# A change to a kernel

A Trainium2 kernel in raw Bass. Each change is traced through the code before it is run; then its result is given, and at the end why.

## The inputs

From the reference program:

~~~python
kernel_name = 'mk_conv_attn_hybrid_d2_conv_nchw128_r4_257eec'
~~~

The reference program's inputs, by name, type and shape:

~~~text
x: float32 [8, 32, 16, 16]
L0_conv_lin1_w: float32 [32, 32]
L0_conv_lin1_b: float32 [32]
L0_conv_dw_w: float32 [32, 1, 3, 3]
L0_conv_dw_b: float32 [32]
L0_conv_fc_in_w: float32 [32, 32]
L0_conv_mam_in_w: float32 [2, 32, 65]
L0_conv_mam_conv_w: float32 [2, 48, 4]
L0_conv_mam_conv_b: float32 [2, 48]
L0_conv_mam_dt_bias: float32 [2, 1]
L0_conv_mam_A_log: float32 [2, 1]
L0_conv_mam_D: float32 [2, 1]
L0_conv_mam_norm_w: float32 [2, 16]
L0_conv_mam_out_w: float32 [2, 16, 32]
L0_conv_fc_out_w: float32 [32, 32]
L0_conv_bn_g: float32 [32]
L0_conv_bn_b: float32 [32]
L0_conv_conv4_w: float32 [32, 32]
L0_conv_conv4_b: float32 [32]
L1_attn_W_Q: float32 [32, 32]
L1_attn_W_K: float32 [32, 32]
L1_attn_W_V: float32 [32, 32]
L1_ffn_router_w: float32 [32, 8]
L1_ffn_router_b: float32 [8]
L1_ffn_expert_w: float32 [8, 32, 32]
L1_ffn_expert_b: float32 [8, 32]
~~~

## The kernel

This version passes the check below. Parts that the changes do not touch are left out, as marked.

~~~python
from contextlib import ExitStack
import concourse.bass as bass
from concourse import mybir
F32 = mybir.dt.float32
BF16 = mybir.dt.bfloat16
ALU = mybir.AluOpType
ACT = mybir.ActivationFunctionType
AX_X = mybir.AxisListType.X
P = 128
B, C, H, W = 8, 32, 16, 16
L = H * W
BQ = P // C
BH = B // BQ
Q = 128
NC = L // Q
NBLK = BH * NC
N = BH * L
DIRS = 2
DI = 16
TAPS1 = 4
FOLDED = 1
PAD = TAPS1 - 1
HP, WP = H + 2, W + 2
E = 8
EPS = 1e-5
MASKED = -1.0e30
PACKS = {
# ... lines 28 to 37 left out
def columns(pack):
    at, out = 0, {}
    for name, width in PACKS[pack]:
        out[name] = (at, at + width)
        at += width
    return out, at
def program(nc, x_in, pa_in, pb_in, pc_in, pd_in, out):
    ctx = ExitStack()
    with ctx:
        def sb(name, shape, dt=F32):
            return ctx.enter_context(nc.sbuf_tensor(name, shape, dt))
        def sem(name):
            return ctx.enter_context(nc.semaphore(name))
        packs = {}
        tiles = {}
        for pack in PACKS:
            where, width = columns(pack)
            tiles[pack] = sb(pack, [P, width])
            for name, (a, b) in where.items():
                packs[name] = tiles[pack][:, a:b]
        x4 = sb("x4", [P, N])
        warm = sb("warm", [P, 512], BF16)
        o1p = sb("o1p", [P, BH, HP, WP])
# ... lines 61 to 121 left out
        nmax = sb("nmax", [P, B, NC])
        nmax_hi = sb("nmax_hi", [P, B, NC], BF16)
        nmax_lo = sb("nmax_lo", [P, B, NC], BF16)
        lden = sb("lden", [P, BH, L])
        rden = sb("rden", [P, BH, L])
        o_n = sb("o_n", [P, BH, L])
        probt = data1[:, :, :, :].rearrange("p g q t -> p (g q t)")[:, 0:B * 384].rearrange("p (b t) -> p b t", b=B)
        t2 = sb("t2", [P, BH, L])
        cen2 = sb("cen2", [P, BH, L])
        c2sq = sb("c2sq", [P, BH, L])
        l2 = sb("l2", [P, BH, L])
        l2r = sb("l2r", [P, BH, L])
        h2 = sb("h2", [P, BH, L])
        top1 = sb("top1", [P, BH, NC * BQ])
        gap = sb("gap", [P, BH, NC * BQ, E])
        gexp = sb("gexp", [P, BH, NC * BQ, E])
        rank1 = sb("rank1", [P, BH, NC * BQ, E])
        best1 = sb("best1", [P, BH, NC * BQ])
        pick1 = sb("pick1", [P, BH, NC * BQ, E])
        rest = sb("rest", [P, BH, NC * BQ, E])
        diff = sb("diff", [P, BH, NC * BQ])
        is2 = sb("is2", [P, BH, NC * BQ, E])
        rank2 = sb("rank2", [P, BH, NC * BQ, E])
        best2 = sb("best2", [P, BH, NC * BQ])
        pick2 = sb("pick2", [P, BH, NC * BQ, E])
        p2 = sb("p2", [P, BH, NC * BQ])
        psum2 = sb("psum2", [P, BH, NC * BQ])
        w1 = sb("w1", [P, BH, NC * BQ])
        either = sb("either", [P, BH, NC * BQ, E])
        wexp = sb("wexp", [P, BH, NC * BQ, E])
        wtok = sb("wtok", [P, BH, NC * BQ, E])
        wtt = sb("wtt", [NC * BQ * E, BH, P])
        mix = lmat[:, :, :].rearrange("p g c -> p (g c)").rearrange("p (k e q c) -> p k e q c", k=NBLK, q=BQ, e=E)
        fin = sb("fin", [P, N])
        banks = ctx.enter_context(nc.psum_tensor("banks", [P, 8, 512], F32))
        bank = [banks[:, i, :] for i in range(8)]
        names = (
            "x_in pa_in pb_in pc_in pd_in stored warmed zeroed ones_ready eps_ready lin1_done lin1_copied "
            "diag_ready conv_part taps_done conv_summed silu_done wc_done wc_copied dt_w_ready proj_w_ready "
            "fold_w_ready dt_done proj_done tap3_ready tapped3 raw_ready centred tapped s1_ready s2_ready "
            "dt_step dt_exp_done dt_log_done dt_ready dt_dir_ready neg_a_ready a_ready da_ready "
            "da_masked cum_done pfx_ready pfxb_done cpfx_ready data1_ready dab_done scanned g_done m_ready "
            "s1t_done s1t_copied wbx_ready h_done h_copied skip_ready y_done yg_ready ysq_ready yms_done "
            "yln_ready yrs_ready yn_ready fold_done out_w_ready mq_ready o_done o_copied bn_stats_done "
            "bn_step bn_avg_done bn_var_ready bn_log bn_rs bn_scale_ready bn_shift_ready conv4_w_ready "
            "shift_done bias_ready conv4_done halved gate_ready x1_ready cen_done cen_ready csq_ready "
            "var_done l1_ready l1r_ready h1_ready q_done q_ready v_done v_copied idz_zeroed bf_ready s_done nmax_ready "
            "hi_ready lo_ready st_done prob_ready o_att_done lden_ready rden_ready o_n_ready t2_ready cen2_done cen2_ready "
            "c2sq_ready var2_done l2_ready l2r_ready h2_ready router_done top1_ready gap_ready gexp_ready rank1_ready "
            "best1_ready pick1_ready rest_ready diff_ready is2_ready rank2_ready best2_ready "
            "p2_ready psum2_ready w1_ready wexp_ready pick2_ready either_ready w_ready wt_done "
            "wt_copied e_done mix_ready last_summed mixed fin_ready".split())
        S = {n: sem(n) for n in names}
        block = ctx.enter_context(nc.Block())
        def blk_of(d, bh, step):
            return NC * bh + (step if d == 0 else NC - 1 - step)
        groups = [(d, bh, step) for d in range(DIRS) for bh in range(BH) for step in range(NC)]
        DT, CUM, HC, PB = 0, 32, 64, 192
        small = bank[7]
        dt_ps = small[:, DT:DT + 32]
        cum_ps = small[:, CUM:CUM + 32].rearrange("p (d g) -> p d g", d=DIRS)
        h_ps = small[:, HC:HC + DIRS * BH * C].rearrange("p (d b c) -> p d b c", d=DIRS, b=BH)
        pb_ps = small[:, PB:PB + BH * Q].rearrange("p (b q) -> p b q", b=BH)
        proj = [bank[i].rearrange("p (b l) -> p b l", b=BH) for i in (2, 3, 6, 1)]
        unit_bank = [bank[6], bank[1]]
        unit = [unit_bank[u % 2][:, 0:L] for u in range(DIRS * BH)]
        yms = [unit_bank[u % 2][:, L:2 * L] for u in range(DIRS * BH)]
        dab_bank = bank[0]
        G0 = 2
        t_part = lambda d, bh: unit_bank[d][:, L * bh:L * bh + L]
        g_ps = banks[:, G0:G0 + BQ, 0:Q]
        o_bank = [bank[0], bank[5]]
        e_bank = [bank[1], bank[6], bank[7], bank[2]]
        lin1_bank = [bank[0], bank[3]]
        conv_bank = [bank[1], bank[4]]
        wt_bank = [bank[4], bank[5]]
        S_BANK = [2, 3, 4, 5, 2, 3, 4, 5]
        ST_BANK = [0, 1, 6, 7, 1, 6, 7, 2]
        O_BANK = [0, 3]
        cen2_bank = bank[4]
        var2_bank = bank[5]
        router_bank = [bank[0], bank[3]]
        mixed_bank = [bank[4], bank[0], bank[3], bank[4]]
        PE_TAPS = [0, 1, 2, 3]
        DVE_TAPS = [4, 5, 6, 7, 8]
        PROJ_ORDER = [0, 2, 3, 1]
        def blocks(ap):
            return ap.rearrange("p (k q) -> p k q", q=Q)
        def half(ap, bh):
            return ap[:, L * bh:L * bh + L]
        def back(ap):
            n = ap.shape[-1]
            return ap[:, n - 1::-1] if len(ap.shape) == 2 else ap[:, :, n - 1::-1]
        def spread(ap, shape):
            names = "p a b"[:2 * len(ap.shape) - 1]
            parts = names.split()
            return ap.rearrange(f"{' '.join(parts[:-1])} ({parts[-1]} o) -> {' '.join(parts)} o", o=1).to_broadcast(shape)
        @block.sync
        def _(sp):
            sp.dma_start(x4[:, :], x_in).then_inc(S["x_in"], 16)
            sp.dma_start(tiles["pb"][:, :], pb_in).then_inc(S["pb_in"], 16)
            sp.dma_start(tiles["pc"][:, :], pc_in).then_inc(S["pc_in"], 16)
            sp.dma_start(tiles["pd"][:, :], pd_in).then_inc(S["pd_in"], 16)
            for k in range(NBLK):
                sp.wait_ge(S["fin_ready"], k + 1)
                sp.dma_start(out[:, k * Q:(k + 1) * Q], fin[:, k * Q:(k + 1) * Q]).then_inc(S["stored"], 16)
            sp.wait_ge(S["stored"], 16 * NBLK)
        @block.gpsimd
        def _(pool):
            pool.memset(o1p[:, :, :, :], 0.0).then_inc(S["zeroed"], 1)
            pool.memset(o4[:, :, :], 0.0).then_inc(S["zeroed"], 1)
            pool.memset(ones[:, :], 1.0).then_inc(S["ones_ready"], 1)
            pool.memset(ones_k[:, :], 1.0).then_inc(S["ones_ready"], 1)
            pool.wait_ge(S["pa_in"], 16)
            pool.wait_ge(S["pb_in"], 16)
            for d in range(DIRS):
                pool.tensor_scalar(skip_w[:, d, :], packs["ident"], packs["skip_d"][:, d:d + 1], None, ALU.mult)\
                    .then_inc(S["skip_ready"], 1)
            def steps(i):
                d, bh, step = groups[i]
                k = blk_of(d, bh, step)
                one = packs["ident"] if d == 0 else packs["rev"]
                pool.wait_ge(S["dt_dir_ready"], 1)
                pool.tensor_tensor(data1[:, i, :, :],
                                   one.rearrange("p (o t) -> p o t", o=1).to_broadcast([P, BQ, Q]),
                                   spread(dt_dir[:, d, BQ * k:BQ * k + BQ], [P, BQ, Q]), ALU.mult)\
                    .then_inc(S["data1_ready"], 1)
            def keep(d, bh):
                i = groups.index((d, bh, 0))
                pool.wait_ge(S["scanned"], i + 1)
                pool.wait_ge(S["s1t_copied"], BH * d + bh + 1)
                pool.tensor_tensor(wbx[:, d, bh, :, :], s1t[:, d, blk_of(d, bh, 0), :, :],
                                   spread(lmat[:, i, Q - 1::Q], [P, BQ, C]), ALU.mult).then_inc(S["wbx_ready"], 1)
            def add_tap3(s):
                pool.wait_ge(S["centred"], 3)
                pool.wait_ge(S["tap3_ready"], s)
                if s > 1:
                    pool.wait_ge(S["tapped3"], s - 1)
                pool.tensor_tensor(pre[:, 3, :, 0:L - s], tap3[:, s - 1, :, s:L], pre[:, 3, :, 0:L - s], ALU.add)\
                    .then_inc(S["tapped3"], 1)
            for i in range(5):
                steps(i)
            keep(0, 0)
            steps(5)
            add_tap3(1)
            add_tap3(2)
            keep(0, 1)
            add_tap3(3)
            steps(6)
            steps(7)
            keep(1, 0)
            keep(1, 1)
            pool.wait_ge(S["pc_in"], 16)
            pool.memset(idz[:, Q:2 * Q], 0.0).then_inc(S["idz_zeroed"], 1)
            pool.wait_ge(S["idz_zeroed"], 1)
            for k in (0, 2):
                pool.tensor_scalar(idz[:, Q * k:Q * k + Q], packs["ident"], 1.0, None, ALU.mult).then_inc(S["bf_ready"], 1)
            pool.tensor_scalar(caus[:, :], packs["causal"], 1.0, None, ALU.mult).then_inc(S["bf_ready"], 1)
            pool.wait_ge(S["x_in"], 16)
            pool.tensor_scalar(b_half[:, :], packs["conv4_b"], 0.5, None, ALU.mult).then_inc(S["halved"], 1)
            pool.tensor_scalar(x_half[:, :], x4[:, :], 0.5, None, ALU.mult).then_inc(S["halved"], 1)
        @block.scalar
        def _(act):
            act.dma_start(tiles["pa"][:, :], pa_in).then_inc(S["pa_in"], 16)
            act.preload_act_table(ACT.Silu)
            act.wait_ge(S["zeroed"], 1)
            act.wait_ge(S["pa_in"], 16)
            for bh in range(BH):
                act.wait_ge(S["lin1_done"], bh + 1)
                act.activation(o1p[:, bh, 1:H + 1, 1:W + 1],
                               lin1_bank[bh][:, 0:L].rearrange("p (h w) -> p h w", h=H),
                               ACT.Identity, bias=packs["lin1_b"]).then_inc(S["lin1_copied"], 1)
            act.wait_ge(S["wc_done"], 1)
            act.activation(wc[:, :], bank[2][:, 0:130], ACT.Copy).then_inc(S["wc_copied"], 1)
            act.wait_ge(S["zeroed"], 2)
            for bh in range(BH):
                act.wait_ge(S["conv_summed"], bh + 1)
                act.activation(o4[:, bh, PAD:PAD + L], convs[:, bh, :], ACT.Silu, bias=packs["dw_b"])\
                   .then_inc(S["silu_done"], 1)
            act.preload_act_table_set("natural_log_exp_and_others")
            act.wait_ge(S["pb_in"], 16)
            act.activation(neg_a[:, :], packs["a_log"], ACT.Exp).then_inc(S["neg_a_ready"], 1)
            def centre_tap(n):
                if n == 3:
                    act.wait_ge(S["raw_ready"], 2)
                else:
                    act.wait_ge(S["proj_done"], PROJ_ORDER.index(n) + 1)
                act.activation(pre[:, n, :, :], raw[:, 1, :, :] if n == 3 else proj[n], ACT.Copy,
                               scale=packs["tap_col"][:, TAPS1 * n + PAD:TAPS1 * n + TAPS1])\
                   .then_inc(S["centred"], 1)
            def raw_copy(n):
                act.wait_ge(S["proj_done"], PROJ_ORDER.index(n) + 1)
                act.activation(raw[:, n - 2, :, :], proj[n], ACT.Copy).then_inc(S["raw_ready"], 1)
            def other_taps(n):
                for s in range(1, TAPS1):
                    col = TAPS1 * n + PAD - s
                    act.activation(tap3[:, s - 1, :, :], raw[:, n - 2, :, :], ACT.Copy,
                                   scale=packs["tap_col"][:, col:col + 1]).then_inc(S["tap3_ready"], 1)
# ... lines 320 to 335 left out
            def silu(n):
                d, g = n // 2, n % 2
                if n == FOLDED:
                    act.wait_ge(S["proj_done"], PROJ_ORDER.index(n) + 1)
                    src = proj[n]
                else:
                    if n == 3:
                        act.wait_ge(S["tapped3"], PAD)
                    else:
                        act.wait_ge(S["tapped"], PAD * (n // 2 + 1))
                    src = pre[:, n, :, :]
                act.activation((s1, s2)[g][:, d, :, :], src, ACT.Silu, bias=packs["conv_b"][:, n:n + 1])\
                   .then_inc(S["s2_ready" if g else "s1_ready"], 1)
            def turn_copy(d, bh):
                act.wait_ge(S["s1t_done"], d + 1)
                act.activation(s1t[:, d, NC * bh:NC * bh + NC, :, :].rearrange("p k q c -> p (k q c)"), t_part(d, bh),
                               ACT.Copy).then_inc(S["s1t_copied"], 1)
            def square(u):
                d, bh = u // BH, u % BH
                act.wait_ge(S["yg_ready"], u + 1)
                act.activation(ysq[:, d, bh, :], yg[:, d, bh, :], ACT.Square).then_inc(S["ysq_ready"], 1)
            def state_copy(d, bh):
                act.wait_ge(S["h_done"], BH * d + bh + 1)
                act.activation(hst[:, d, bh, :], h_ps[:, d, bh, :], ACT.Copy).then_inc(S["h_copied"], 1)
# ... lines 360 to 373 left out
            def rms(u):
                d, bh = u // BH, u % BH
                act.wait_ge(S["yms_done"], u + 1)
                act.activation(yln[:, d, bh, :], yms[u], ACT.Ln, bias=eps[:, :]).then_inc(S["yln_ready"], 1)
                act.wait_ge(S["yln_ready"], u + 1)
                act.activation(yrs[:, d, bh, :], yln[:, d, bh, :], ACT.Exp, scale=-0.5).then_inc(S["yrs_ready"], 1)
            act.wait_ge(S["eps_ready"], 1)
            state_copy(0, 1)
            rms(0)
# ... lines 383 to 412 left out
            def value_copy(bh):
                act.wait_ge(S["v_done"], bh + 1)
                act.activation(val[:, NC * bh:NC * bh + NC, :, :].rearrange("p k q c -> p (k q c)"),
                               bank[6 + bh][:, 0:L], ACT.Copy).then_inc(S["v_copied"], 1)
            def probabilities(b):
                act.wait_ge(S["st_done"], b + 1)
                act.activation(probt[:, b, :], bank[ST_BANK[b]][:, 0:384], ACT.Exp).then_inc(S["prob_ready"], 1)
            def inverse_sums(bh):
                act.wait_ge(S["o_att_done"], bh + 1)
                act.activation(lden[:, bh, :], half(bank[O_BANK[bh]], 1), ACT.Ln).then_inc(S["lden_ready"], 1)
                act.wait_ge(S["lden_ready"], bh + 1)
                act.activation(rden[:, bh, :], lden[:, bh, :], ACT.Exp, scale=-1.0).then_inc(S["rden_ready"], 1)
            def ln2_square(bh):
                act.wait_ge(S["cen2_done"], bh + 1)
                act.activation(c2sq[:, bh, :], cen2_bank[:, 0:L], ACT.Square).then_inc(S["c2sq_ready"], 1)
            def ln2_root(bh):
                act.wait_ge(S["var2_done"], bh + 1)
                act.activation(l2[:, bh, :], var2_bank[:, 0:L], ACT.Ln, bias=eps[:, :]).then_inc(S["l2_ready"], 1)
                act.wait_ge(S["l2_ready"], bh + 1)
                act.activation(l2r[:, bh, :], l2[:, bh, :], ACT.Exp, scale=-0.5).then_inc(S["l2r_ready"], 1)
            def gap_exp(bh):
                act.wait_ge(S["gap_ready"], bh + 1)
                act.activation(gexp[:, bh, :, :], gap[:, bh, :, :], ACT.Exp).then_inc(S["gexp_ready"], 1)
            def second_exp(bh):
                act.wait_ge(S["diff_ready"], bh + 1)
                act.activation(p2[:, bh, :], diff[:, bh, :], ACT.Exp).then_inc(S["p2_ready"], 1)
            def w_copy(bh):
                act.wait_ge(S["wt_done"], bh + 1)
                act.activation(wtt[:, bh, :], wt_bank[bh][0:NC * BQ * E, 0:Q], ACT.Copy)\
                   .then_inc(S["wt_copied"], 1)
            def store_copy(k):
                act.wait_ge(S["mixed"], k + 1)
                act.activation(fin[:, k * Q:(k + 1) * Q], mixed_bank[k][:, 0:Q], ACT.Copy)\
                   .then_inc(S["fin_ready"], 1)
            value_copy(0)
            value_copy(1)
            for b in range(BQ):
                probabilities(b)
            inverse_sums(0)
            for b in range(BQ, B):
                probabilities(b)
            ln2_square(0)
            ln2_root(0)
            inverse_sums(1)
            ln2_square(1)
            gap_exp(0)
            second_exp(0)
            ln2_root(1)
            w_copy(0)
            gap_exp(1)
            second_exp(1)
            store_copy(0)
            store_copy(1)
            w_copy(1)
        @block.tensor
        def _(pe):
            def keep_warm(n, scratch=7):
                for _ in range(n):
                    pe.matmul(bank[scratch][:, :], warm[:, 0:P], warm[:, :], start=True, stop=True)
            pe.wait_ge(S["warmed"], 1)
            keep_warm(6, 7)
            pe.wait_ge(S["pa_in"], 16)
            pe.wait_ge(S["x_in"], 16)
            for bh in range(BH):
                pe.matmul(lin1_bank[bh][:, 0:L], packs["lin1"], half(x4[:, :], bh), start=True, stop=True)\
                  .then_inc(S["lin1_done"], 1)
            pe.wait_ge(S["pb_in"], 16)
            pe.matmul(bank[2][:, 0:130], packs["fc_in_t"][0:C, :], packs["mam_in"][0:C, :],
                      start=True, stop=True).then_inc(S["wc_done"], 1)
            pe.wait_ge(S["diag_ready"], len(PE_TAPS))
            for bh in range(BH):
                pe.wait_ge(S["lin1_copied"], bh + 1)
                for i, t in enumerate(PE_TAPS):
                    mm = pe.matmul(conv_bank[bh][:, 0:L], diag[:, t, :],
                                   o1p[:, bh, t // 3:t // 3 + H, t % 3:t % 3 + W],
                                   start=(i == 0), stop=(i == len(PE_TAPS) - 1))
                mm.then_inc(S["conv_part"], 1)
            pe.wait_ge(S["pc_in"], 16)
            for d in range(DIRS):
                pe.matmul(bank[6][:, P * d:P * d + P], packs["out_t"][0:C, P * d:P * d + P],
                          packs["fc_out"][0:C, :], start=True, stop=True)
            pe.matmul(bank[6][:, 2 * P:3 * P], packs["wq_t"][0:C, :], packs["wk_t"][0:C, :],
                      start=True, stop=True).then_inc(S["fold_done"], 1)
            keep_warm(2, 7)
            pe.wait_ge(S["dt_w_ready"], 1)
            for bh in range(BH):
                pe.wait_ge(S["silu_done"], bh + 1)
                for c in range(NC):
                    k = NC * bh + c
                    mm = pe.matmul(dt_ps[:, 8 * k:8 * k + 8], o4[:, bh, PAD + Q * c:PAD + Q * c + Q],
                                   dt_w[:, :, :], start=True, stop=True)
            mm.then_inc(S["dt_done"], 1)
            def project(n):
                pe.wait_ge(S["proj_w_ready"], 1)
                pe.wait_ge(S["wc_copied"], 1)
                if n == 2:
                    pe.wait_ge(S["out_w_ready"], DIRS)
                    pe.wait_ge(S["mq_ready"], 1)
                pe.matmul(proj[n], proj_w[:, n, :, :], o4[:, :, PAD:PAD + L], start=True, stop=True).then_inc(S["proj_done"], 1)
            def project_folded():
                pe.wait_ge(S["fold_w_ready"], 1)
                for k in range(TAPS1):
                    at = k if FOLDED < 2 else 2 * PAD - k
                    mm = pe.matmul(proj[FOLDED], fold_w[:, k, :, :], o4[:, :, at:at + L],
                                   start=(k == 0), stop=(k == TAPS1 - 1))
                mm.then_inc(S["proj_done"], 1)
            def decay_sums():
                pe.wait_ge(S["a_ready"], 1)
                for d in range(DIRS):
                    pe.matmul(cum_ps[:, d, :], packs["tri"][:, P * d:P * d + P],
                              a_tok[:, :].rearrange("p (k d q) -> p d k q", d=DIRS, q=BQ)[:, d, :, :],
                              start=True, stop=True).then_inc(S["cum_done"], 1)
            def transposed(d):
                pe.wait_ge(S["s1_ready"], d + 1)
                pe.wait_ge(S["raw_ready"], d + 1)
                for bh in range(BH):
                    for c in range(NC):
                        mm = pe.transpose(t_part(d, bh)[:, Q * c:Q * c + Q], s1[:, d, bh, Q * c:Q * c + Q], packs["ident"])
                mm.then_inc(S["s1t_done"], 1)
            def skipped(i):
                d, bh, step = groups[i]
                k, u = blk_of(d, bh, step), i // 2
                pe.wait_ge(S["skip_ready"], d + 1)
                pe.wait_ge(S["s1t_copied"], BH if u == 0 else BH * DIRS)
                if u >= 2:
                    pe.wait_ge(S["yln_ready"], u - 1)
                at = slice(Q * (k % NC), Q * (k % NC) + Q)
                for q in range(BQ):
                    r = slice(C * q, C * q + C)
                    pe.matmul(unit[u][r, at], skip_w[r, d, r], s1[r, d, bh, at], start=True, stop=False)
            def decays(i):
                d, bh, step = groups[i]
                k = blk_of(d, bh, step)
                if i == 0:
                    pe.wait_ge(S["da_masked"], 1)
                    pe.wait_ge(S["conv_summed"], 2)
                else:
                    pe.wait_ge(S["scanned"], i)
                for q in range(BQ):
                    col = 8 * k + 4 * d + q
                    mm = pe.transpose(dab_bank[:, Q * q:Q * q + Q],
                                      da[:, col:col + 1].to_broadcast([P, P]),
                                      packs["ident"] if d == 0 else packs["rev"])
                mm.then_inc(S["dab_done"], 1)
            def products(i):
                d, bh, step = groups[i]
                k = blk_of(d, bh, step)
                pe.wait_ge(S["s1_ready"], d + 1)
                pe.wait_ge(S["s2_ready"], d + 1)
                if i:
                    pe.wait_ge(S["m_ready"], i)
                at = slice(Q * (k % NC), Q * (k % NC) + Q)
                for q in range(BQ):
                    r = slice(C * q, C * q + DI)
                    c = s2[r, d, bh, at]
                    mm = pe.matmul(g_ps[:, q, :], s1[r, d, bh, at], c if d == 0 else back(c), start=True, stop=True)
                mm.then_inc(S["g_done"], 1)
            def prefix_rows(d):
                pe.wait_ge(S["pfx_ready"], DIRS * BH)
                if d == 1:
                    pe.wait_ge(S["cpfx_ready"], 1)
                    pe.wait_ge(S["h_copied"], BH)
                for bh in range(BH):
                    mm = pe.transpose(pb_ps[:, bh, :], pfx[:, d, bh, :, :].rearrange("p q c -> p (q c)"),
                                      packs["ident"])
                mm.then_inc(S["pfxb_done"], 1)
            def states(d, bh):
                pe.wait_ge(S["s1t_copied"], BH * d + bh + 1)
                pe.wait_ge(S["wbx_ready"], BH * d + bh + 1)
                pe.wait_ge(S["cpfx_ready"], d + 1)
                if d + bh:
                    pe.wait_ge(S["h_copied"], BH * d + bh)
                k = blk_of(d, bh, 0)
                for q in range(BQ):
                    mm = pe.matmul(h_ps[C * q:C * q + C, d, bh, :], s1t[:, d, k, q, :], wbx[:, d, bh, q, :],
                                   start=True, stop=True)
                mm.then_inc(S["h_done"], 1)
            def output_of(i, q):
                k = blk_of(*groups[i])
                return unit[i // 2][C * q:C * q + C, Q * (k % NC):Q * (k % NC) + Q]
            def output_terms(i):
                d, bh, step = groups[i]
                k = blk_of(d, bh, step)
                pe.wait_ge(S["m_ready"], i + 1)
                pe.wait_ge(S["s1t_copied"], BH * d + bh + 1)
                for q in range(BQ):
                    m = mmat[:, i, q, :]
                    mm = pe.matmul(output_of(i, q), s1t[:, d, k, q, :], m if d == 0 else back(m), start=False, stop=(step == 0))
                if step == 0:
                    mm.then_inc(S["y_done"], 1)
            def output_carry(i):
                d, bh, step = groups[i]
                pe.wait_ge(S["h_copied"], BH * d + bh + 1)
                pe.wait_ge(S["cpfx_ready"], d + 1)
                for q in range(BQ):
                    r = slice(C * q, C * q + DI)
                    mm = pe.matmul(output_of(i, q), hst[r, d, bh, :], cpfx[r, d, bh, :], start=False, stop=True)
                mm.then_inc(S["y_done"], 1)
            def outputs(i):
                output_terms(i)
                if groups[i][2] == 1:
                    output_carry(i)
            def mean_squares(u):
                d, bh = u // BH, u % BH
                pe.wait_ge(S["ysq_ready"], u + 1)
                pe.matmul(yms[u], packs["mean16"], ysq[:, d, bh, :], start=True, stop=True)\
                  .then_inc(S["yms_done"], 1)
            project(0)
            project(2)
            project(3)
            decay_sums()
            decays(0)
            project_folded()
            transposed(0)
            decays(1)
            prefix_rows(0)
            products(0)
            decays(2)
            skipped(0)
            products(1)
            outputs(0)
            states(0, 0)
            transposed(1)
            decays(3)
            products(2)
            skipped(1)
            outputs(1)
            decays(4)
            products(3)
            skipped(2)
            outputs(2)
            states(0, 1)
            decays(5)
            mean_squares(0)
            products(4)
            prefix_rows(1)
            skipped(3)
            outputs(3)
            decays(6)
            products(5)
            skipped(4)
            outputs(4)
            states(1, 0)
            decays(7)
            products(6)
            mean_squares(1)
            skipped(5)
            outputs(5)
            products(7)
            skipped(6)
            states(1, 1)
            outputs(6)
            skipped(7)
            output_terms(7)
            mean_squares(2)
            output_carry(7)
            def mixer_out(d, bh):
                pe.wait_ge(S["scanned"], 8)
                pe.wait_ge(S["m_ready"], 8)
                pe.wait_ge(S["out_w_ready"], 2)
                pe.wait_ge(S["yn_ready"], BH * d + bh + 1)
                mm = pe.matmul(o_bank[bh][:, 0:L], out_w[:, d, :], yn[:, d, bh, :], start=(d == 0), stop=(d == 1))
                if d == 1:
                    mm.then_inc(S["o_done"], 1)
# ... lines 677 to 679 left out
            mixer_out(1, 0)
            keep_warm(1, 6)
            mixer_out(1, 1)
            keep_warm(1, 6)
            pe.wait_ge(S["bn_step"], 2)
            pe.matmul(bank[7][:, 0:2], packs["bn_avg"], bn_mv[:, :], start=True, stop=True).then_inc(S["bn_avg_done"], 1)
            keep_warm(5, 6)
            pe.wait_ge(S["bn_shift_ready"], 1)
            pe.matmul(bank[7][:, 2:3], packs["conv4"], bn_v[:, 4:5], start=True, stop=True).then_inc(S["shift_done"], 1)
            pe.wait_ge(S["conv4_w_ready"], 1)
            pe.wait_ge(S["m_ready"], 8)
            for bh in range(BH):
                pe.wait_ge(S["o_copied"], bh + 1)
                pe.matmul(bank[2 + bh][:, 0:L], conv4_w[:, :], osb[:, bh, :], start=True, stop=True)\
                  .then_inc(S["conv4_done"], 1)
            keep_warm(3, 6)
            for bh in range(BH):
                pe.wait_ge(S["x1_ready"], bh + 1)
# ... lines 698 to 704 left out
            def query(bh):
                pe.wait_ge(S["cen_ready"], bh + 1)
                pe.matmul(bank[bh][:, 0:L], mq[:, :], cen[:, bh, :], start=True, stop=True).then_inc(S["q_done"], 1)
            def values(bh):
                pe.wait_ge(S["h1_ready"], bh + 1)
                for c in range(NC):
                    mm = pe.matmul(bank[6 + bh][:, Q * c:Q * c + Q], h1[:, bh, Q * c:Q * c + Q], packs["wv"],
                                   start=True, stop=True)
                mm.then_inc(S["v_done"], 1)
            twice = idb.rearrange("p (o t) -> p o t", o=1).to_broadcast([P, 2, P])
            def score_mask(b):
                if b < 2:
                    pe.wait_ge(S["bf_ready"], 3)
                    pe.wait_ge(S["gate_ready"], 2)
                elif b < BQ:
                    pe.wait_ge(S["cen_ready"], b - 1)
                else:
                    pe.wait_ge(S["nmax_ready"], NC * (b // 2 - 1))
                pe.matmul(bank[S_BANK[b]][:, 0:384], idb, caus[:, :], start=True, stop=False)
            def scores(bh):
                pe.wait_ge(S["q_ready"], bh + 1)
                pe.wait_ge(S["h1_ready"], bh + 1)
                for q in range(BQ):
                    r = slice(C * q, C * q + C)
                    pe.matmul(bank[S_BANK[BQ * bh + q]][:, Q:3 * Q], qt[r, bh, Q:L], h1[r, bh, :], start=False, stop=False)
                for q in range(BQ):
                    r = slice(C * q, C * q + C)
                    pe.matmul(bank[S_BANK[BQ * bh + q]][:, 0:Q], qt[r, bh, 0:Q], h1[r, bh, 0:Q], start=False, stop=True)\
                      .then_inc(S["s_done"], 1)
            def turned_mask(b):
                if b < 2:
                    pe.wait_ge(S["q_ready"], b + 1)
                elif b < BQ:
                    pe.wait_ge(S["v_copied"], b - 1)
                elif b < B - 1:
                    pe.wait_ge(S["prob_ready"], b - BQ + 2)
                else:
                    pe.wait_ge(S["nmax_ready"], 3 * NC)
                pe.matmul(bank[ST_BANK[b]][:, 0:384], caus[:, 0:Q], idz[:, :], start=True, stop=False)
            def turned_scores(bh):
                for q in range(BQ):
                    r = slice(C * q, C * q + C)
                    pe.matmul(bank[ST_BANK[BQ * bh + q]][:, 0:L], h1[r, bh, 0:Q], qt[r, bh, :], start=False, stop=False)
                for q in range(BQ):
                    r = slice(C * q, C * q + C)
                    pe.matmul(bank[ST_BANK[BQ * bh + q]][:, L:3 * Q], h1[r, bh, Q:L], qt[r, bh, Q:L], start=False, stop=False)
            def less_max(b):
                pe.wait_ge(S["hi_ready"], b // 2 + 1)
                pe.wait_ge(S["lo_ready"], b // 2 + 1)
                st = bank[ST_BANK[b]]
                for part in (nmax_hi, nmax_lo):
                    pe.matmul(st[:, 0:Q], part[:, b, 0:1].to_broadcast([P, P]), idb, start=False, stop=False)
                    mm = pe.matmul(st[:, Q:3 * Q].rearrange("p (k t) -> p k t", t=Q), part[:, b, 1:2].to_broadcast([P, P]), twice,
                                   start=False, stop=part is nmax_lo)
                mm.then_inc(S["st_done"], 1)
            def attend(bh):
                pe.wait_ge(S["v_copied"], bh + 1)
                pe.wait_ge(S["ones_ready"], 2)
                pe.wait_ge(S["prob_ready"], BQ * (bh + 1))
                if bh == 1:
                    pe.wait_ge(S["nmax_ready"], 3 * NC)
                for part in range(2):
                    for k in range(NC):
                        for q in range(BQ):
                            b = BQ * bh + q
                            to = bank[O_BANK[bh]][C * q:C * q + C, L * part + Q * k:L * part + L]
                            by = ones_k[:, :] if part else val[:, NC * bh + k, q, :]
                            mm = pe.matmul(to, by, probt[:, b, 0:L] if k == 0 else probt[:, b, L:3 * Q],
                                           start=(k == 0), stop=(k == 1))
                mm.then_inc(S["o_att_done"], 1)
            def centre2(bh):
                pe.wait_ge(S["t2_ready"], bh + 1)
                if bh == 0:
                    pe.wait_ge(S["nmax_ready"], B)
                else:
                    pe.wait_ge(S["cen2_ready"], 1)
                pe.matmul(cen2_bank[:, 0:L], packs["centre"], t2[:, bh, :], start=True, stop=True).then_inc(S["cen2_done"], 1)
            def variance2(bh):
                pe.wait_ge(S["c2sq_ready"], bh + 1)
                if bh:
                    pe.wait_ge(S["l2_ready"], 1)
                pe.matmul(var2_bank[:, 0:L], packs["mean32"], c2sq[:, bh, :], start=True, stop=True)\
                  .then_inc(S["var2_done"], 1)
            def route_bias(bh):
                pe.wait_ge(S["pd_in"], 16)
                pe.wait_ge(S["ones_ready"], 1)
                pe.wait_ge(S["o_n_ready"], bh + 1)
                pe.matmul(router_bank[bh][:, 0:NC * BQ * E], ones[:, :], packs["router_b"][0:1, 0:NC * BQ * E],
                          start=True, stop=False)
            def route(bh):
                pe.wait_ge(S["h2_ready"], bh + 1)
                for c in range(NC):
                    mm = pe.matmul(router_bank[bh][:, BQ * E * c:BQ * E * (c + 1)], h2[:, bh, Q * c:Q * c + Q],
                                   packs["router"], start=False, stop=(c == NC - 1))
                mm.then_inc(S["router_done"], 1)
            def experts(j):
                q, bh = j % BQ, j // BQ
                r = slice(C * q, C * q + C)
                pe.wait_ge(S["h2_ready"], bh + 1)
                if j == 0:
                    pe.wait_ge(S["prob_ready"], B)
                if j >= 4:
                    pe.wait_ge(S["mix_ready"], j - 3)
                for i in range(2):
                    mm = pe.matmul(e_bank[q][:, 256 * i:256 * i + 256], h2[r, bh, Q * i:Q * i + Q],
                                   packs["experts"][r, :], start=True, stop=True)
                mm.then_inc(S["e_done"], 1)
            def weights_turned(bh):
                pe.wait_ge(S["w_ready"], bh + 1)
                pe.wait_ge(S["cen2_ready"], BH)
                pe.transpose(wt_bank[bh][0:NC * BQ * E, 0:Q], wtok[:, bh, :, :], packs["ident"])\
                  .then_inc(S["wt_done"], 1)
            def expert_bias(bh):
                pe.wait_ge(S["wt_copied"], bh + 1)
                pe.wait_ge(S["gap_ready"], bh + 1)
                if bh:
                    pe.wait_ge(S["fin_ready"], 1)
                for c in range(NC):
                    r = slice(BQ * E * c, BQ * E * (c + 1))
                    pe.matmul(mixed_bank[NC * bh + c][:, 0:Q], packs["experts_b"][r, :], wtt[r, bh, :], start=True, stop=False)
            def residual_term(k):
                pe.matmul(mixed_bank[k][:, 0:Q], packs["ident"], t2[:, 0, Q * k:Q * k + Q], start=False, stop=False)
            def mixed(k):
                o = mixed_bank[k][:, 0:Q]
                if k == NBLK - 1:
                    pe.wait_ge(S["last_summed"], 1)
                else:
                    pe.wait_ge(S["mix_ready"], BQ if k < NC else 2 * BQ)
                terms = E // 2 if k == NBLK - 1 else E
                for e in range(terms):
                    mm = pe.matmul(o, mix[:, k, e, :, :], packs["ident"], start=False, stop=(e == terms - 1))
                mm.then_inc(S["mixed"], 1)
# ... lines 837 to 862 left out
            route_bias(0)
            keep_warm(1, 5)
            variance2(0)
            attend(1)
# ... lines 867 to 869 left out
            pe.wait_ge(S["l2_ready"], 1)
            keep_warm(1, 5)
            centre2(1)
            experts(2)
# ... lines 874 to 876 left out
            pe.wait_ge(S["cen2_ready"], BH)
            keep_warm(4, 4)
            route(1)
            weights_turned(0)
            pe.wait_ge(S["l2_ready"], BH)
            keep_warm(6, 5)
            experts(4)
            experts(5)
# ... lines 885 to 896 left out
        def _(dve):
            dve.memset(warm[:, :], 0.0).then_inc(S["warmed"], 1)
            dve.memset(eps[:, :], EPS).then_inc(S["eps_ready"], 1)
            dve.wait_ge(S["pa_in"], 16)
            for t in PE_TAPS:
                dve.tensor_scalar(diag[:, t, :], packs["ident"], packs["dw"][:, t:t + 1], None, ALU.mult)\
                   .then_inc(S["diag_ready"], 1)
            steps = 0
            for i, t in enumerate(DVE_TAPS):
                for bh in range(BH):
                    win = o1p[:, bh, t // 3:t // 3 + H, t % 3:t % 3 + W]
                    to = conv[:, i % 2, bh, :].rearrange("p (h w) -> p h w", h=H)
                    if i == 0:
                        dve.wait_ge(S["lin1_copied"], bh + 1)
                        dve.tensor_scalar(to, win, packs["dw"][:, t:t + 1], None, ALU.mult)\
                           .then_inc(S["taps_done"], 1)
                    else:
                        dve.wait_ge(S["taps_done"], steps - 1)
                        dve.scalar_tensor_tensor(to, win, packs["dw"][:, t:t + 1],
# ... lines 916 to 918 left out
            for bh in range(BH):
                dve.wait_ge(S["conv_part"], bh + 1)
                dve.wait_ge(S["taps_done"], steps - 1 + bh)
                dve.tensor_tensor(convs[:, bh, :], conv_bank[bh][:, 0:L],
                                  conv[:, (len(DVE_TAPS) + 1) % 2, bh, :], ALU.add).then_inc(S["conv_summed"], 1)
            dve.wait_ge(S["pb_in"], 16)
            dve.wait_ge(S["wc_copied"], 1)
            mask_q = packs["mask4"].rearrange("p (o q) -> p o q", o=1)
# ... lines 927 to 932 left out
            dve.wait_ge(S["fold_done"], 1)
            dve.wait_ge(S["pc_in"], 16)
            for d in range(DIRS):
                dve.scalar_tensor_tensor(out_w[:, d, :], bank[6][:, P * d:P * d + P], packs["norm_w"][:, d:d + 1],
# ... lines 937 to 957 left out
            dve.wait_ge(S["da_ready"], 1)
            dve.tensor_tensor(da[:, :], da[:, :], packs["keep_da"], ALU.mult).then_inc(S["da_masked"], 1)
            def tap(n, s):
                if s == 1:
                    dve.wait_ge(S["centred"], n // 2 + 1)
                else:
                    dve.wait_ge(S["tapped"], PAD * (n // 2) + s - 1)
                if n == 2:
                    dve.wait_ge(S["raw_ready"], 1)
                src = raw[:, 0, :, :] if n == 2 else proj[n]
                to, of = (slice(s, L), slice(0, L - s)) if n < 2 else (slice(0, L - s), slice(s, L))
                col = TAPS1 * n + PAD - s
                dve.scalar_tensor_tensor(pre[:, n, :, to], src[:, :, of], packs["tap_col"][:, col:col + 1],
                                         pre[:, n, :, to], ALU.mult, ALU.add).then_inc(S["tapped"], 1)
            def scan(i):
                dve.wait_ge(S["dab_done"], i + 1)
                dve.wait_ge(S["data1_ready"], i + 1)
                dve.tensor_tensor_scan(lmat[:, i, :], dab_bank, data1[:, i, :, :].rearrange("p q t -> p (q t)"), 0.0,
                                       ALU.mult, ALU.add).then_inc(S["scanned"], 1)
            def times(i):
                dve.wait_ge(S["g_done"], i + 1)
                dve.wait_ge(S["scanned"], i + 1)
                dve.tensor_tensor(mmat[:, i, :, :], g_ps,
                                  lmat[:, i, :].rearrange("p (q t) -> p q t", q=BQ), ALU.mult)\
                   .then_inc(S["m_ready"], 1)
            def prefix(d):
                dve.wait_ge(S["pfxb_done"], d + 1)
                c1 = 1 if d == 0 else 0
                dve.wait_ge(S["s2_ready"], d + 1)
                dve.tensor_tensor(cpfx[:, d, :, :], pb_ps,
                                  s2[:, d, :, Q * c1:Q * c1 + Q], ALU.mult).then_inc(S["cpfx_ready"], 1)
            def gated(u):
                d, bh = u // BH, u % BH
                dve.wait_ge(S["y_done"], 2 * (u + 1))
                dve.tensor_tensor(yg[:, d, bh, :], unit[u], s2[:, d, bh, :], ALU.mult)\
                   .then_inc(S["yg_ready"], 1)
            def normed(u):
                d, bh = u // BH, u % BH
                dve.wait_ge(S["yrs_ready"], u + 1)
                dve.tensor_tensor(yn[:, d, bh, :], yg[:, d, bh, :], yrs[:, d, bh, :], ALU.mult)\
                   .then_inc(S["yn_ready"], 1)
# ... lines 999 to 1066 left out
            def row_max(p):
                dve.wait_ge(S["s_done"], 2 * p + 2)
                sc = banks[:, S_BANK[2 * p]:S_BANK[2 * p] + 2, :]
                dve.tensor_reduce(nmax[:, 2 * p:2 * p + 2, 0], sc[:, :, 0:Q], AX_X, ALU.max, negate=True)\
                   .then_inc(S["nmax_ready"], 1)
                dve.tensor_reduce(nmax[:, 2 * p:2 * p + 2, 1], sc[:, :, Q:3 * Q], AX_X, ALU.max, negate=True)\
                   .then_inc(S["nmax_ready"], 1)
            def split_max(p):
                dve.wait_ge(S["nmax_ready"], NC * (p + 1))
                dve.tensor_copy(nmax_hi[:, 2 * p:2 * p + 2, :], nmax[:, 2 * p:2 * p + 2, :]).then_inc(S["hi_ready"], 1)
                dve.wait_ge(S["hi_ready"], p + 1)
                dve.tensor_tensor(nmax_lo[:, 2 * p:2 * p + 2, :], nmax[:, 2 * p:2 * p + 2, :], nmax_hi[:, 2 * p:2 * p + 2, :],
                                  ALU.subtract).then_inc(S["lo_ready"], 1)
            def residual(bh):
                dve.wait_ge(S["rden_ready"], bh + 1)
                dve.tensor_tensor(o_n[:, bh, :], half(bank[O_BANK[bh]], 0), rden[:, bh, :], ALU.mult).then_inc(S["o_n_ready"], 1)
                dve.wait_ge(S["o_n_ready"], bh + 1)
                dve.tensor_tensor(t2[:, bh, :], o_n[:, bh, :], x1[:, bh, :], ALU.add).then_inc(S["t2_ready"], 1)
            def ln2_centred(bh):
                dve.wait_ge(S["c2sq_ready"], bh + 1)
                dve.tensor_copy(cen2[:, bh, :], cen2_bank[:, 0:L]).then_inc(S["cen2_ready"], 1)
            def ln2_scale(bh):
                dve.wait_ge(S["l2r_ready"], bh + 1)
                dve.wait_ge(S["cen2_ready"], bh + 1)
                dve.tensor_tensor(h2[:, bh, :], cen2[:, bh, :], l2r[:, bh, :], ALU.mult).then_inc(S["h2_ready"], 1)
# ... lines 1092 to 1094 left out
            def find_top1(bh):
                dve.wait_ge(S["router_done"], bh + 1)
                dve.tensor_reduce(top1[:, bh, :], logits[bh], AX_X, ALU.max).then_inc(S["top1_ready"], 1)
            def find_gap(bh):
                dve.wait_ge(S["top1_ready"], bh + 1)
                dve.tensor_tensor(gap[:, bh, :, :], logits[bh], over(top1, bh), ALU.subtract).then_inc(S["gap_ready"], 1)
            def find_rank1(bh):
                dve.wait_ge(S["gap_ready"], bh + 1)
                dve.scalar_tensor_tensor(rank1[:, bh, :, :], gap[:, bh, :, :], 0.0, rank, ALU.is_equal, ALU.mult)\
                   .then_inc(S["rank1_ready"], 1)
            def find_best1(bh):
                dve.wait_ge(S["rank1_ready"], bh + 1)
                dve.tensor_reduce(best1[:, bh, :], rank1[:, bh, :, :], AX_X, ALU.max).then_inc(S["best1_ready"], 1)
            def find_pick1(bh):
                dve.wait_ge(S["best1_ready"], bh + 1)
                dve.tensor_tensor(pick1[:, bh, :, :], rank1[:, bh, :, :], over(best1, bh), ALU.is_equal)\
                   .then_inc(S["pick1_ready"], 1)
            def find_rest(bh):
                dve.wait_ge(S["pick1_ready"], bh + 1)
                dve.scalar_tensor_tensor(rest[:, bh, :, :], pick1[:, bh, :, :], MASKED, gap[:, bh, :, :],
                                         ALU.mult, ALU.add).then_inc(S["rest_ready"], 1)
            def find_diff(bh):
                dve.wait_ge(S["rest_ready"], bh + 1)
                dve.tensor_reduce(diff[:, bh, :], rest[:, bh, :, :], AX_X, ALU.max).then_inc(S["diff_ready"], 1)
            def find_is2(bh):
                dve.wait_ge(S["diff_ready"], bh + 1)
                dve.tensor_tensor(is2[:, bh, :, :], rest[:, bh, :, :], over(diff, bh), ALU.is_equal)\
                   .then_inc(S["is2_ready"], 1)
            def find_rank2(bh):
                dve.wait_ge(S["is2_ready"], bh + 1)
                dve.tensor_tensor(rank2[:, bh, :, :], is2[:, bh, :, :], rank, ALU.mult).then_inc(S["rank2_ready"], 1)
            def find_best2(bh):
                dve.wait_ge(S["rank2_ready"], bh + 1)
                dve.tensor_reduce(best2[:, bh, :], rank2[:, bh, :, :], AX_X, ALU.max).then_inc(S["best2_ready"], 1)
            def find_psum2(bh):
                dve.wait_ge(S["p2_ready"], bh + 1)
                dve.tensor_scalar(psum2[:, bh, :], p2[:, bh, :], 1.0, None, ALU.add).then_inc(S["psum2_ready"], 1)
            def find_w1(bh):
                dve.wait_ge(S["psum2_ready"], bh + 1)
                dve.reciprocal(w1[:, bh, :], psum2[:, bh, :]).then_inc(S["w1_ready"], 1)
            def find_wexp(bh):
                dve.wait_ge(S["w1_ready"], bh + 1)
                dve.wait_ge(S["gexp_ready"], bh + 1)
                dve.tensor_tensor(wexp[:, bh, :, :], gexp[:, bh, :, :], over(w1, bh), ALU.mult).then_inc(S["wexp_ready"], 1)
            def find_pick2(bh):
                dve.wait_ge(S["best2_ready"], bh + 1)
                dve.tensor_tensor(pick2[:, bh, :, :], rank2[:, bh, :, :], over(best2, bh), ALU.is_equal)\
                   .then_inc(S["pick2_ready"], 1)
            def find_either(bh):
                dve.wait_ge(S["pick2_ready"], bh + 1)
                dve.tensor_tensor(either[:, bh, :, :], pick1[:, bh, :, :], pick2[:, bh, :, :], ALU.add).then_inc(S["either_ready"], 1)
            def find_weights(bh):
                dve.wait_ge(S["either_ready"], bh + 1)
                dve.wait_ge(S["wexp_ready"], bh + 1)
                dve.tensor_tensor(wtok[:, bh, :, :], either[:, bh, :, :], wexp[:, bh, :, :], ALU.mult).then_inc(S["w_ready"], 1)
            def weighted(q, blks):
                bh = blks[0] // NC
                c0, n = blks[0] % NC, len(blks)
                dve.wait_ge(S["e_done"], BQ * bh + q + 1)
                dve.wait_ge(S["w_ready"], bh + 1)
                w4 = wtok[:, bh, :, :].rearrange("p (k q) e -> p k q e", q=BQ)
                dve.tensor_tensor(mix[:, blks[0]:blks[0] + n, :, q, :],
                                  e_bank[q][:, :].rearrange("p (k e c) -> p k e c", k=NC, e=E)[:, c0:c0 + n, :, :],
                                  w4[:, c0:c0 + n, q, :].rearrange("p k (e o) -> p k e o", o=1).to_broadcast([P, n, E, C]),
                                  ALU.mult).then_inc(S["mix_ready"], 1)
# ... lines 1160 to 1207 left out
            def finish(k):
                dve.wait_ge(S["mixed"], k + 1)
                dve.tensor_tensor(fin[:, k * Q:(k + 1) * Q], mixed_bank[k][:, 0:Q], t2[:, 1, Q * (k - NC):Q * (k - NC) + Q], ALU.add)\
                   .then_inc(S["fin_ready"], 1)
# ... lines 1212 to 1217 left out
def pack_inputs(inp):
# ... lines 1219 to 1224 left out
    def rep(a):
        return np.tile(a.reshape(C, -1), (BQ, 1))
    def bd(a):
        n = a.shape[1]
        o = np.zeros((P, BQ * n), f)
        for q in range(BQ):
            o[C * q:C * q + C, n * q:n * q + n] = a
        return o
    def top(a):
        o = np.zeros((P, a.shape[1]), f)
        o[:C] = a
        return o
    def upper(cols):
        o = np.zeros((P, DIRS), f)
        for d in range(DIRS):
            for q in range(BQ):
                o[C * q + DI:C * q + C, d] = cols[d]
        return o
# ... lines 1243 to 1247 left out
    v["fc_in_t"] = top(np.tile(get("fc_in_w").T, (1, BQ)))
# ... lines 1249 to 1261 left out
    v["taps"] = np.tile(taps[FOLDED // 2, FOLDED % 2].reshape(1, -1), (P, 1))
    v["tap_col"] = np.tile(taps.transpose(3, 0, 1, 2).reshape(C, 16), (BQ, 1))
    v["conv_b"] = conv_b.reshape(P, 4)
    v["mask4"] = (img[:, None] == np.arange(BQ)[None]).astype(f)
    per_unit = lambda a: np.tile(np.broadcast_to(a.reshape(1, DIRS, 1), (NBLK, DIRS, BQ)).reshape(1, -1), (P, 1))
# ... lines 1267 to 1279 left out
    v["fc_out"] = top(np.tile(get("fc_out_w"), (1, BQ)))
# ... lines 1281 to 1289 left out
    v["wq_t"] = top(np.tile(g["L1_attn_W_Q"].T, (1, BQ)))
    v["wk_t"] = top(np.tile(g["L1_attn_W_K"].T, (1, BQ)))
# ... lines 1292 to 1295 left out
    v["router_b"] = np.tile(g["L1_ffn_router_b"].reshape(1, E), (P, 16))
    v["experts"] = np.tile(g["L1_ffn_expert_w"].transpose(1, 0, 2).reshape(C, E * C), (BQ, 1))
# ... lines 1298 to 1300 left out
    v["experts_b"] = np.tile(eb.reshape(BQ * E, P), (BQ, 1))
    v["rank"] = np.tile((E - np.arange(E, dtype=f)).reshape(1, E), (P, 16))
    arrays = {"x4": np.ascontiguousarray(
        g["x"].reshape(BH, BQ, C, L).transpose(1, 2, 0, 3).reshape(P, N))}
    for pack, parts in PACKS.items():
# ... lines 1306 to 1309 left out
def kernel(**inputs):
# ... lines 1311 to 1316 left out
    args = [nc.dram_tensor(f"in_{n}", a.shape, _mybir.dt.float32, kind="ExternalInput").ap()
            for n, a in arrays.items()]
    out = nc.dram_tensor("out_0", (P, N), _mybir.dt.float32, kind="ExternalOutput").ap()
# ... lines 1320 to 1324 left out
~~~

## The check

Each version is built for the chip and then run in the instruction-level simulator with its race detector on. The run must end, and the outputs must be finite and agree with the reference within bounds. A version can fail by a data race, a semaphore race, a deadlock, NaN or inf, wrong values, a read of memory that it has not written, or a refusal by the build. The simulator fills memory that was never written with NaN and refuses most reads of bytes that still belong to an earlier tile.

## Change 1, to the kernel above

~~~diff
--- before.py
+++ after.py
@@ -156,7 +156,7 @@
         banks = ctx.enter_context(nc.psum_tensor("banks", [P, 8, 512], F32))
         bank = [banks[:, i, :] for i in range(8)]
         names = (
-            "x_in pa_in pb_in pc_in pd_in stored warmed zeroed ones_ready eps_ready lin1_done lin1_copied "
+            "x_in x_in_1 pa_in pb_in pc_in pd_in stored warmed zeroed ones_ready eps_ready lin1_done lin1_copied "
             "diag_ready conv_part taps_done conv_summed silu_done wc_done wc_copied dt_w_ready proj_w_ready "
             "fold_w_ready dt_done proj_done tap3_ready tapped3 raw_ready centred tapped s1_ready s2_ready "
             "dt_step dt_exp_done dt_log_done dt_ready dt_dir_ready neg_a_ready a_ready da_ready "
@@ -218,7 +218,8 @@
             return ap.rearrange(f"{' '.join(parts[:-1])} ({parts[-1]} o) -> {' '.join(parts)} o", o=1).to_broadcast(shape)
         @block.sync
         def _(sp):
-            sp.dma_start(x4[:, :], x_in).then_inc(S["x_in"], 16)
+            for bh in range(BH):
+                sp.dma_start(x4[:, L * bh:L * bh + L], x_in[:, L * bh:L * bh + L]).then_inc(S["x_in_1" if bh else "x_in"], 16)
             sp.dma_start(tiles["pb"][:, :], pb_in).then_inc(S["pb_in"], 16)
             sp.dma_start(tiles["pc"][:, :], pc_in).then_inc(S["pc_in"], 16)
             sp.dma_start(tiles["pd"][:, :], pd_in).then_inc(S["pd_in"], 16)
@@ -242,6 +243,7 @@
                 k = blk_of(d, bh, step)
                 one = packs["ident"] if d == 0 else packs["rev"]
                 pool.wait_ge(S["dt_dir_ready"], 1)
+                pool.wait_ge(S["da_masked"], 1)
                 pool.tensor_tensor(data1[:, i, :, :],
                                    one.rearrange("p (o t) -> p o t", o=1).to_broadcast([P, BQ, Q]),
                                    spread(dt_dir[:, d, BQ * k:BQ * k + BQ], [P, BQ, Q]), ALU.mult)\
@@ -278,6 +280,7 @@
                 pool.tensor_scalar(idz[:, Q * k:Q * k + Q], packs["ident"], 1.0, None, ALU.mult).then_inc(S["bf_ready"], 1)
             pool.tensor_scalar(caus[:, :], packs["causal"], 1.0, None, ALU.mult).then_inc(S["bf_ready"], 1)
             pool.wait_ge(S["x_in"], 16)
+            pool.wait_ge(S["x_in_1"], 16)
             pool.tensor_scalar(b_half[:, :], packs["conv4_b"], 0.5, None, ALU.mult).then_inc(S["halved"], 1)
             pool.tensor_scalar(x_half[:, :], x4[:, :], 0.5, None, ALU.mult).then_inc(S["halved"], 1)
         @block.scalar
@@ -472,8 +475,8 @@
             pe.wait_ge(S["warmed"], 1)
             keep_warm(6, 7)
             pe.wait_ge(S["pa_in"], 16)
-            pe.wait_ge(S["x_in"], 16)
-            for bh in range(BH):
+            for bh in range(BH):
+                pe.wait_ge(S["x_in_1" if bh else "x_in"], 16)
                 pe.matmul(lin1_bank[bh][:, 0:L], packs["lin1"], half(x4[:, :], bh), start=True, stop=True)\
                   .then_inc(S["lin1_done"], 1)
             pe.wait_ge(S["pb_in"], 16)
@@ -627,6 +630,8 @@
             decays(1)
             prefix_rows(0)
             products(0)
+            pe.wait_ge(S["raw_ready"], DIRS)
+            keep_warm(6, 1)
             decays(2)
             skipped(0)
             products(1)
~~~

### Trace

1. The hunks in order:
- `names` gains `x_in_1`.
- The sync queue splits the `x4` load into two column halves, on `x_in` and `x_in_1`.
- `steps(i)` on gpsimd gains a wait on `da_masked`.
- gpsimd gains an `x_in_1` wait before `b_half` and `x_half`.
- The lin1 loop on the tensor queue waits on one half per trip.
- After `products(0)` the tensor queue gains `wait_ge(raw_ready, 2)` and `keep_warm(6, 1)`, six matmuls into bank 1.

2. Names. The rows of `names` add up to 139 before and 140 after, against the 256 on the core, of which some are reserved. `x_in_1` is a dictionary key and clashes with nothing.

3. The load. L = 256, BH = 2, N = 512. Trip 0 moves columns 0:256 and raises `x_in` to 16; trip 1 moves 256:512 and raises `x_in_1` to 16. Together they cover `x4` once. Each semaphore has a single DMA behind it, so 16 means that the half has landed; the Trainium skill's DMA page warns about two DMAs sharing a semaphore, and these do not. Source and destination slices are both [128, 256] fp32, legal for a plain copy from SP.

4. Readers of `x4`. In lin1, bh = 0 reads `half(x4, 0)` = 0:256 after `x_in` 16; bh = 1 reads 256:512 after `x_in_1` 16. `x_half` on gpsimd reads all 512 columns after both waits. Might an omitted reader hold only the old wait? Any reader behind `lin1_copied` 2 inherits `lin1_done` 2, hence both halves. The printed DVE taps wait on `lin1_copied` bh+1 for both halves. Omitted lines show nothing further.

5. Can `da_masked` in `steps(0)` close a cycle? DVE raises it once after `da_ready`; eight waits for 1 are all met by that. The pool output held back is `data1`, whose printed reader is `scan(i)`; that needs `dab_done` i+1, and `decays(0)` itself waits on `da_masked`. The later pool work, `keep(0, 0)`, needs `scanned` 1, so it already followed `da_masked`. `add_tap3` follows `keep(0, 0)` in queue order. The wait only delays `steps(0..4)`; work before it (`zeroed`, `ones_ready`, `skip_ready`) is untouched. No cycle.

6. Who holds bank 1 when the six matmuls write columns 0:512 on all partitions? Owners are `conv_bank[0]`, `proj[3]`, `unit_bank[1]` and `e_bank[0]`. `conv_bank[0]` is read for `conv_summed` 1, which precedes `silu_done` 1, waited for by the tensor queue before the dt matmuls. `proj[3]` is written by `project(3)` and read by `raw_copy(3)`; `centre_tap(3)` and `silu(3)` read `raw` and `pre`, not the bank. `tap(n, s)` takes `proj[n]` only for n other than 2, and `add_tap3` places n = 3 elsewhere, on gpsimd.

7. Does `raw_ready` 2 cover `raw_copy(3)`? Two raw copies exist, n = 2 and n = 3, on one strictly FIFO queue, so the value 2 means that both completed, whichever came first. `transposed(1)` uses the same value before overwriting bank 1. This closes the read-before-overwrite question.

8. Is a bank 1 value needed after the warm matmuls? Following items: `decays(2)` writes bank 0, `skipped(0)` and `outputs(0)` bank 6 (unit 0), `products(1)` banks 2 to 5, `states(0,0)` bank 7. `transposed(1)` then rewrites all four 128-column blocks of bank 1, in program order on the same engine. `skipped(2)`, the first with u = 1, opens with `start=True`, clearing bits over its bank and quadrant. So the bits left set by the warm matmuls add nothing. `warm` is zeroed under `warmed`, and nothing printed rewrites it.

9. Can the earlier wait hang? `raw_copy(3)` waits on `proj_done` 3; PROJ_ORDER puts n = 3 at index 2, issued third, ahead of `decay_sums`. A hang would need the scalar queue to put `raw_copy(3)` after something only later tensor work supplies, such as `state_copy(0, 0)`. That call order is in omitted lines. The printed lines show no such dependence, and `centre_tap(3)` and `other_taps(3)` also need the raw copy before `silu(3)`.

10. Weighing: loads, added gpsimd waits and semaphore count are closed. The riskiest new access is the warm write into bank 1 over `proj[3]`, closed by `pe.wait_ge(S["raw_ready"], DIRS)`. The residual risk is the unprinted scalar order making that wait circular. The forecast is that the version should pass.

Verdict before the run: it passes the check (chance of passing: 90 in 100).

### Result

The version passed the check. It also gave the right result on a Trainium2 chip.

## Why change 1 passed

A near version failed with a semaphore race:

~~~text
SemaphoreRace: PE (I-321) waits for semaphore $100 x_in >= 16, which can be met by SP (I-52) (incremented it to 16) and also by SP (I-53) (incremented it to 32): on hardware the wait may pass after either.
~~~

From that version to this one:

~~~diff
--- before.py
+++ after.py
@@ -157,5 +157,5 @@
         bank = [banks[:, i, :] for i in range(8)]
         names = (
-            "x_in pa_in pb_in pc_in pd_in stored warmed zeroed ones_ready eps_ready lin1_done lin1_copied "
+            "x_in x_in_1 pa_in pb_in pc_in pd_in stored warmed zeroed ones_ready eps_ready lin1_done lin1_copied "
             "diag_ready conv_part taps_done conv_summed silu_done wc_done wc_copied dt_w_ready proj_w_ready "
             "fold_w_ready dt_done proj_done tap3_ready tapped3 raw_ready centred tapped s1_ready s2_ready "
@@ -220,5 +220,5 @@
         def _(sp):
             for bh in range(BH):
-                sp.dma_start(x4[:, L * bh:L * bh + L], x_in[:, L * bh:L * bh + L]).then_inc(S["x_in"], 16)
+                sp.dma_start(x4[:, L * bh:L * bh + L], x_in[:, L * bh:L * bh + L]).then_inc(S["x_in_1" if bh else "x_in"], 16)
             sp.dma_start(tiles["pb"][:, :], pb_in).then_inc(S["pb_in"], 16)
             sp.dma_start(tiles["pc"][:, :], pc_in).then_inc(S["pc_in"], 16)
@@ -281,4 +281,5 @@
             pool.tensor_scalar(caus[:, :], packs["causal"], 1.0, None, ALU.mult).then_inc(S["bf_ready"], 1)
             pool.wait_ge(S["x_in"], 16)
+            pool.wait_ge(S["x_in_1"], 16)
             pool.tensor_scalar(b_half[:, :], packs["conv4_b"], 0.5, None, ALU.mult).then_inc(S["halved"], 1)
             pool.tensor_scalar(x_half[:, :], x4[:, :], 0.5, None, ALU.mult).then_inc(S["halved"], 1)
@@ -476,5 +477,5 @@
             pe.wait_ge(S["pa_in"], 16)
             for bh in range(BH):
-                pe.wait_ge(S["x_in"], 16 * BH if bh else 16)
+                pe.wait_ge(S["x_in_1" if bh else "x_in"], 16)
                 pe.matmul(lin1_bank[bh][:, 0:L], packs["lin1"], half(x4[:, :], bh), start=True, stop=True)\
                   .then_inc(S["lin1_done"], 1)
~~~

The easiest place to break was lin1's first wait. In the near version both half loads raised `S["x_in"]`, and the tensor queue waited for 16 before reading columns 0:256. The message says PE (I-321) can be satisfied by SP (I-52), which reached 16, or SP (I-53), which reached 32.

The deciding rule comes from the message and the DMA page of the Trainium skill. A DMA's 16 is made of per-engine increments, so two DMAs in flight on one semaphore can fill each other's count before the first has fully landed.

Here `S["x_in_1" if bh else "x_in"]` gives each half its own semaphore, and lin1 waits on the matching one. Pool reads all of `x4` for `x_half`; the near version's lone `x_in >= 16` there did not by itself cover the second half, and the added `x_in_1` wait does; Pool's earlier `scanned` waits already follow both lin1 matmuls. The message does not name that Pool wait.

The six warm matmuls overwrite bank 1, which held `proj[3]`. `pe.wait_ge(S["raw_ready"], DIRS)` places them after `raw_copy(3)`. `transposed(1)` then rewrites the bank, and `skipped(2)` opens unit 1 with `start=True`. The new `da_masked` wait adds no cycle, because `decays(0)` already needs it. The version also gave the right result on a chip.

The trace in hindsight. The forecast was right. Step 3 decided it for the loads: a single DMA stands behind each semaphore, which is exactly what the near version lacked. Steps 6 to 8 closed the bank 1 overwrite, and 139 and 140 semaphore names recount correctly.

Step 6 is false in "Owners are `conv_bank[0]`, `proj[3]`, `unit_bank[1]` and `e_bank[0]`": bank 1 also serves `query(1)` through `bank[bh]` and two `ST_BANK` entries. Both come after the warm matmuls, so the finding stands.

Step 9 rested on the unprinted scalar call order; the run shows no hang there. Step 4 left unprinted readers of `x4` open; the passing run reported none unordered.

To carry over. When one DMA load is split into pieces that are in flight together, check that each piece has its own semaphore, unless every wait on a shared one is for the full count of all the pieces, and that every reader, including one on another engine that reads the whole tile, is ordered after each piece it touches, by a wait of its own or through another wait.
